# A change to a kernel

A Trainium2 kernel in raw Bass. Each change is traced through the code before it is run; then its result is given, and at the end why.

## The inputs

From the reference program:

~~~python
kernel_name = 'mk_perceiver_d1_seqx_r2_f9c0ec'
~~~

The reference program's inputs, by name, type and shape:

~~~text
x: float32 [2, 128, 512]
ctx_1024: float32 [2, 2048, 512]
mask_BxS2_bf0: bool [2, 2048]
L0_xattn_wq: float32 [512, 512]
L0_xattn_bq: float32 [512]
L0_xattn_wk: float32 [512, 512]
L0_xattn_bk: float32 [512]
L0_xattn_wv: float32 [512, 512]
L0_xattn_bv: float32 [512]
L0_xattn_wo: float32 [512, 512]
L0_xattn_bo: float32 [512]
L0_attn_Wq: float32 [512, 512]
L0_attn_bq: float32 [512]
L0_attn_Wk: float32 [512, 512]
L0_attn_bk: float32 [512]
L0_attn_Wv: float32 [512, 512]
L0_attn_bv: float32 [512]
L0_attn_Wo: float32 [512, 512]
L0_attn_bo: float32 [512]
L0_ffn_gate_w: float32 [8, 512]
L0_ffn_w1: float32 [8, 512, 512]
L0_ffn_b1: float32 [8, 512]
L0_ffn_w2: float32 [8, 512, 512]
L0_ffn_b2: float32 [8, 512]
L0_ffn_w3: float32 [8, 512, 512]
L0_ffn_b3: float32 [8, 512]
L0_ffn_sw1: float32 [512, 512]
L0_ffn_sb1: float32 [512]
L0_ffn_sw2: float32 [512, 512]
L0_ffn_sb2: float32 [512]
L0_ffn_sw3: float32 [512, 512]
L0_ffn_sb3: float32 [512]
~~~

## The kernel

This version passes the check below. Parts that the changes do not touch are left out, as marked.

~~~python
from contextlib import ExitStack
import concourse.bass as bass
from concourse import mybir
F32 = mybir.dt.float32
F32R = mybir.dt.float32r
U8 = mybir.dt.uint8
ALU = mybir.AluOpType
ACT = mybir.ActivationFunctionType
AX = mybir.AxisListType
P = 128
BANK = 512
B, T, D = 2, 128, 512
TOK = B * T
S2 = 2048
H, HD = 16, 32
IC = D // P
HPC = P // HD
# ... lines 18 to 20 left out
STAGES = 2 * B
HS = H // 2
OC = HS // HPC
HW = OC * P
CK = 256
NCH = S2 // CK
KT = S2 // P
PAIRS = HS // 2
STEPS = KT // 2
STAGE_STEPS = PAIRS * STEPS
UNITS = 2 * HS
# ... lines 32 to 37 left out
TB = 3
PTS = 3
PB = 4
KROWS = 3 * HD + 1
E = 8
NE = E + 1
GATE_STEPS = 3 + 6 * B
FC = 4
def perceiver_kernel(nc, x, ctxT, mask, xwT, xbias, awT, abias, rowbias, gateT,
                     w1, w3, w2, eb, eb2, out):
    q_dram = nc.dram_tensor("q_stack", [3 * HD, IC, HPC, TOK], F32, kind="Internal").ap()
    mask_dram = nc.dram_tensor("mask_row", [B, S2], F32, kind="Internal").ap()
    ctx = ExitStack()
    with ctx:
        def sb(name, shape, dt=F32, scope=ctx):
            return scope.enter_context(nc.sbuf_tensor(name, shape, dt))
        def sem(name):
            return ctx.enter_context(nc.semaphore(name))
        ident = sb("ident", [P, P])
        bias_x = sb("bias_x", [P, 3, IC])
        bias_a = sb("bias_a", [P, 3, IC])
        aT = sb("aT", [P, IC, TOK])
        stat = sb("stat", [P, B, 6])
        mv = sb("mv", [P, B, 2])
# ... lines 62 to 67 stand in the diff
        w_lo = sb("w_lo", [P, 2, IC, HW], F32R, proj)
        proj.close()
        wo_x = sb("wo_x", [P, IC, D])
        swq = sb("swq", [P, IC, D])
        x1 = sb("x1", [P, B, D])
        rb_x = sb("rb_x", [P, D])
        rb_a = sb("rb_a", [P, D])
        att = ExitStack()
        craw = sb("craw", [P, 2, IC, CK], F32, att)
        c_hi = sb("c_hi", [P, 2, IC, CK], F32R, att)
# ... lines 78 to 85 stand in the diff
        den = sb("den", [P, OC, 2, HPC], F32, att)
# ... lines 87 to 102 stand in the diff
        q_raw = prob[:, 3, 0:IC * TOK].rearrange("p (c t) -> p c t", c=IC)
        att.close()
        late = ExitStack()
        xn = sb("xn", [P, B, D], F32, late)
        xnT = sb("xnT", [P, IC, TOK], F32, late)
# ... lines 108 to 110 left out
        ebs = sb("ebs", [P, 2, NE, FC], F32, late)
        b2s = sb("b2s", [NE, D], F32, late)
# ... lines 113 to 116 left out
        comb = sb("comb", [P, B, NE], F32, late)
        combT = sb("combT", [NE, TOK], F32, late)
        silu = sb("silu", [P, 2, TOK], F32, late)
        gf = sb("gf", [P, 2, TOK], F32, late)
        g_hi = sb("g_hi", [P, 2, FC, TOK], F32R, late)
        g_lo = sb("g_lo", [P, 2, FC, TOK], F32R, late)
# ... lines 123 to 146 left out
        S = ctx.enter_context(nc.psum_tensor("S", [P, 4, BANK], F32))
        TP = ctx.enter_context(nc.psum_tensor("TP", [P, TB, BANK], F32))
        O = ctx.enter_context(nc.psum_tensor("O", [P, BANK], F32))
        mask_in, x_in, wq_in, bias_in = sem("mask_in"), sem("x_in"), sem("wq_in"), sem("bias_in")
        consts = sem("consts")
        ones_made = sem("ones_made")
        mask_made, mask_stored = sem("mask_made"), sem("mask_stored")
        ln_stat, ln_mv, ln_std, ln_rstd, ln_done = (sem(n) for n in ("ln_stat", "ln_mv", "ln_std", "ln_rstd", "ln_done"))
        xT_mm, xT_out = sem("xT_mm"), sem("xT_out")
        q_mm, q_made, q_hi_out, q_lo_out, q_stored = sem("q_mm"), sem("q_made"), sem("q_hi_out"), sem("q_lo_out"), sem("q_stored")
        wraw_in = [sem("wraw_in_k"), sem("wraw_in_v")]
        craw_in = [sem("craw_in_0"), sem("craw_in_1")]
        w_hi_made, w_made = sem("w_hi_made"), sem("w_made")
        c_hi_made, c01_made, c_made = sem("c_hi_made"), sem("c01_made"), sem("c_made")
        k_mm, k_hi_out, k_out = sem("k_mm"), sem("k_hi_out"), sem("k_out")
        k_stacked = [[sem(f"k_stacked_{g}_{n}") for n in range(2)] for g in range(HPC)]
        v_mm, v_hi_out, v_out = sem("v_mm"), sem("v_hi_out"), sem("v_out")
        q_stacked = sem("q_stacked")
# ... lines 165 to 171 stand in the diff
        sp_mm = sem("sp_mm")
        sq_out, sk_out, sv_out, causal_made = sem("sq_out"), sem("sk_out"), sem("sv_out"), sem("causal_made")
        ss_mm, ss_max, ss_exp, ss_rd, ss_normed, sT_mm, sT_out = (
            sem(n) for n in ("ss_mm", "ss_max", "ss_exp", "ss_rd", "ss_normed", "sT_mm", "sT_out"))
        so_mm, so_out, bo2_added, oproj2_mm, x2_done = (sem(n) for n in ("so_mm", "so_out", "bo2_added", "oproj2_mm", "x2_done"))
        x3_hi_made, x3_made = sem("x3_hi_made"), sem("x3_made")
        gate_mm, gate_step, gate_exp, combT_mm, combT_out, b2_mm, acc_step = (
            sem(n) for n in ("gate_mm", "gate_step", "gate_exp", "combT_mm", "combT_out", "b2_mm", "acc_step"))
        eraw_in = [sem(f"eraw_in_{n}") for n in ("w1", "w3", "w2")]
        e_hi_made, e_made = sem("e_hi_made"), sem("e_made")
        h_mm, silu_made, g_made, g_hi_made, g_split, y_mm = (
            sem(n) for n in ("h_mm", "silu_made", "g_made", "g_hi_made", "g_split", "y_mm"))
        out_stored = sem("out_stored")
        KST = 3 * 16
        QST = 2 * 16
        QSTORED = 3 * HPC * 16
        PROJ = [x for c in range(NCH - 2) for x in (("K", c), ("V", c))] + [
# ... lines 189 to 194 stand in the diff
            return ap.bitcast(F32)
        def all_stages(eng, first, stage):
            first()
            stage(0, False)
            with eng.Fori(1, STAGES - 1) as s:
                stage(s, False)
            stage(STAGES - 1, True)
        def all_experts(eng, expert):
            expert(0, 0, True, False)
            expert(1, 1, False, False)
            with eng.Fori(1, NE // 2) as k:
                expert(2 * k, 0, False, False)
                expert(2 * k + 1, 1, False, False)
            expert(NE - 1, 0, False, True)
        def e_hi(slot):
            return (e_hi0, e_hi1)[slot]
        def e_lo(slot):
            return (e_lo0, e_lo1)[slot]
# ... lines 213 to 221 left out
        def _(sp):
            def first():
                sp.dma_start(x_a, x.rearrange("b t d -> t b d")).then_inc(x_in, 16)
                sp.dma_start(wq_a, xwT[0]).then_inc(wq_in, 16)
                sp.dma_start(bias_x[:, :, :], xbias).then_inc(bias_in, 16)
                sp.dma_start(bias_a[:, :, :], abias).then_inc(bias_in, 16)
                sp.dma_start(mask_u, mask).then_inc(mask_in, 16)
                sp.wait_ge(mask_made, 5)
                sp.dma_start(mask_dram, f32(mask_r)).then_inc(mask_stored, 16)
                sp.wait_ge(q_lo_out, 2)
                for g in range(HPC):
                    for n, part in enumerate((q_hi, q_hi, q_lo)):
                        sp.dma_start(q_dram[n * HD:(n + 1) * HD, :, g, :],
                                     f32(part[g * HD:(g + 1) * HD])).then_inc(q_stored, 16)
                sp.wait_ge(mask_stored, 16)
                sp.wait_ge(q_stored, QSTORED)
            def stage(s, last):
                b, half = s // 2, s % 2
                for c in range(NCH):
                    if c == 0:
                        sp.wait_ge(s_mm, UNITS * s)
# ... lines 243 to 248 left out
                    if c % 2:
                        sp.wait_ge(k_hi_out, s * NCH + c + 1)
                        for g in range(HPC):
                            rows = slice(g * HD, (g + 1) * HD)
                            for at, part in ((0, 0), (2 * HD, 0), (HD, 1)):
                                if g == 0 and part == 1:
                                    sp.wait_ge(k_out, s * NCH + c + 1)
                                sp.dma_start(f32(kst[at:at + HD, :, g, (c - 1) * CK:(c + 1) * CK]),
                                             k_parts[c // 2 % 2][rows, part]).then_inc(k_stacked[g][c // 2 % 2], 16)
            all_stages(sp, first, stage)
            sp.wait_ge(v_mm, STAGES * NCH)
            sp.dma_start(wo_x[:, :, :], xwT[3]).then_inc(late_w[0], 16)
            sp.dma_start(x1[:, :, :], x.rearrange("b t d -> t b d")).then_inc(x1_in, 16)
            sp.dma_start(rb_x[:, :], rowbias[0].partition_broadcast(P)).then_inc(row_in, 16)
            sp.dma_start(rb_a[:, :], rowbias[1].partition_broadcast(P)).then_inc(row_in, 16)
            sp.dma_start(swq[:, :, :], awT[0]).then_inc(late_w[1], 16)
            sp.wait_ge(a_done, STAGES * OC)
            for n, (w, src) in enumerate(((swk, awT[1]), (swv, awT[2]), (swo, awT[3]))):
                sp.dma_start(w[:, :, :], src).then_inc(late_w[2 + n], 16)
            sp.dma_start(rb_v[:, :], rowbias[2].partition_broadcast(P)).then_inc(rb_v_in, 16)
            def ffn_small():
                sp.dma_start(gw[:, :, :], gateT).then_inc(ffn_small_in, 16)
                sp.dma_start(ebs[:, :, :, :], eb).then_inc(ffn_small_in, 16)
                sp.dma_start(b2s[:, :], eb2).then_inc(ffn_small_in, 16)
            def expert(e, slot, first_one, last_one):
                for k, w in enumerate((w1, w3, w2)):
                    if not first_one:
                        sp.wait_ge(e_made, 3 * e + k - 2)
                    sp.dma_start(eraw[:, k], w[e] if isinstance(e, int) else w[bass.ds(e, 1)].rearrange(
                        "e p c d -> (e p) c d")).then_inc(eraw_in[k], 16)
# ... lines 279 to 291 stand in the diff
                for n in range(2):
                    pool.wait_ge(w_hi_made, 2 * s + 3 + n)
                    nc.gpsimd.tensor_tensor(w_lo[:, n], wraw[:, n], f32(w_hi[:, n]), ALU.subtract).then_inc(w_made, 1)
                for c in range(2):
                    pool.wait_ge(c_hi_made, (s + 1) * NCH + c + 1)
                    nc.gpsimd.tensor_tensor(c_lo[:, c], craw[:, c], f32(c_hi[:, c]), ALU.subtract).then_inc(c01_made, 1)
            def constants():
                nc.gpsimd.memset(ident[:, :], 0.0).then_inc(consts, 1)
                nc.gpsimd.memset(epsc[:, :], EPS).then_inc(consts, 1)
# ... lines 301 to 306 stand in the diff
            pool.wait_ge(consts, 4)
            nc.gpsimd.affine_select(out=causal[:, :], in_=causal[:, :], compare_op=ALU.is_ge, fill=NEG,
                                    base=0, pattern=[[-1, T]], channel_multiplier=1).then_inc(consts, 1)
            for n in range(B * HPC):
                pool.wait_ge(ss_rd, n + 1)
                nc.gpsimd.tensor_tensor(sc_s[:, n], sc_s[:, n], srd[:, n, :].unsqueeze(2).to_broadcast([P, IC, T]),
# ... lines 313 to 320 stand in the diff
                                              stop=(ic == IC - 1 and n == 2))
                return mm
            def plain(out_ap, a, b):
                for ic in range(IC):
                    mm = nc.tensor.matmul(out_ap, a(ic), b(ic), start=(ic == 0), stop=(ic == IC - 1))
                return mm
            def transpose_x(n, src):
                for b in range(B):
                    pe.wait_ge(ln_done, B * n + b + 1)
                    for ic in range(IC):
                        mm = nc.tensor.transpose(TP[:, b, ic * P:(ic + 1) * P], src[:, b, ic * P:(ic + 1) * P],
                                                 ident[:, :])
                    mm.then_inc(xT_mm, 1)
            def first():
                pe.wait_ge(consts, 3)
# ... lines 336 to 339 left out
                for oc in range(IC):
                    mm = plain(S[:, oc // 2, (oc % 2) * TOK:(oc % 2 + 1) * TOK],
                               lambda ic: wq_a[:, ic, oc * P:(oc + 1) * P], lambda ic: xnT_a[:, ic, :])
                    if oc % 2:
                        mm.then_inc(q_mm, 1)
            def project_k(s, c):
# ... lines 346 to 350 left out
                for o in range(OC):
                    cols = slice(o * P, (o + 1) * P)
                    mm = products(TP[:, c % 2, o * CK:(o + 1) * CK],
                                  lambda ic: (w_hi[:, 0, ic, cols], w_lo[:, 0, ic, cols]),
                                  lambda ic: (c_hi[:, c % 2, ic, :], c_lo[:, c % 2, ic, :]))
                mm.then_inc(k_mm, 1)
            def project_v(s, c):
                bank = TP[:, 2, :] if c % 2 == 0 else O[:, :]
                if c >= 2:
                    pe.wait_ge(v_out, s * NCH + c - 1)
                if c == 1:
                    pe.wait_ge(o_out, s * PAIRS)
                for k in range(CK // P):
                    keys = slice(k * P, (k + 1) * P)
                    mm = products(bank[:, k * HW:(k + 1) * HW],
                                  lambda ic: (c_hi[:, c % 2, ic, keys], c_lo[:, c % 2, ic, keys]),
                                  lambda ic: (w_hi[:, 1, ic, :], w_lo[:, 1, ic, :]))
                mm.then_inc(v_mm, 1)
            def scores(s, u):
                h, half = unit(u)
                if u == 0:
                    pe.wait_ge(q_stacked, QST * (s + 1))
                    pe.wait_ge(o_normed, s)
                half_in, all_in = KST * (NCH // 4 * s + 1), KST * (NCH // 4) * (s + 1)
                for g, n, count in {0: [(0, 0, half_in), (0, 1, half_in)], 1: [(1, 0, half_in), (1, 1, half_in)],
                                    2: [(0, 0, all_in), (0, 1, all_in)], 3: [(1, 0, all_in), (1, 1, all_in)],
# ... lines 377 to 382 stand in the diff
                    keys = slice((2 * half + n) * BANK, (2 * half + n + 1) * BANK)
# ... lines 384 to 389 stand in the diff
                    pe.wait_ge(exp_done, UNITS * s + 4 * p + 4 * j // STEPS + 2)
                if g >= TB:
                    pe.wait_ge(pt_out, s * STAGE_STEPS + g - TB + 1)
                elif g == 0:
                    pe.wait_ge(k_out, (s + 1) * NCH)
                elif g == 2:
                    pe.wait_ge(v_out, s * NCH + NCH - 1)
                for k in range(2):
                    for hl in range(2):
                        kt = 2 * j + k
                        mm = nc.tensor.transpose(TP[:, g % TB, (2 * k + hl) * P:(2 * k + hl + 1) * P],
                                                 prob[:, (2 * p + hl) % 4, kt * P:(kt + 1) * P], ident[:, :])
                mm.then_inc(t_mm, 1)
            def times_v(s, g):
                p, j = g // STEPS, g % STEPS
                pe.wait_ge(pt_out, s * STAGE_STEPS + g + 1)
                if g == 0:
# ... lines 407 to 423 stand in the diff
                            times_v(s, g - LAG)
                        if g in SCORES_AT and g >= 2:
                            scores(s, SCORES_AT[g])
                        transposes(s, g)
                        if g < 2:
# ... lines 429 to 442 stand in the diff
                    pe.wait_ge(a_done, STAGES // B * OC)
                else:
                    pe.wait_ge(a_done, STAGES * OC)
                plain(S[:, 1 + b, :], lambda ic: aT[:, ic, b * T:(b + 1) * T], lambda ic: wo_x[:, ic, :]).then_inc(oproj_mm, 1)
# ... lines 447 to 449 left out
            for n, w in enumerate((swq, swk)):
                pe.wait_ge(late_w[1 + n], 16)
                for oc in range(IC):
                    mm = plain(S[:, 2 * n + oc // 2, (oc % 2) * TOK:(oc % 2 + 1) * TOK],
                               lambda ic: w[:, ic, oc * P:(oc + 1) * P], lambda ic: xnT[:, ic, :])
                    if oc % 2:
                        mm.then_inc(sp_mm, 1)
            def self_v(b):
                pe.wait_ge(late_w[3], 16)
                plain(TP[:, b, :], lambda ic: xnT[:, ic, b * T:(b + 1) * T], lambda ic: swv[:, ic, :]).then_inc(sp_mm, 1)
            def self_scores(n):
# ... lines 461 to 469 left out
                for oc in range(IC):
                    mm = nc.tensor.matmul(S[:, g, oc * T:(oc + 1) * T],
# ... lines 472 to 474 left out
                mm.then_inc(ss_mm, 1)
            def self_transposes(n):
# ... lines 477 to 481 left out
                for oc in range(IC):
                    mm = nc.tensor.transpose(TP[:, n % 2, oc * T:(oc + 1) * T], sc_s[:, n, oc, :], ident[:, :])
                mm.then_inc(sT_mm, 1)
            def self_times_v(n):
# ... lines 486 to 488 left out
                for oc in range(IC):
                    h = HPC * oc + g
                    mm = nc.tensor.matmul(out_bank[g * HD:(g + 1) * HD, oc * T:(oc + 1) * T],
                                          v_s[:, b, h * HD:(h + 1) * HD], pt_s[:, n % PTS, oc, :], start=True, stop=True)
                mm.then_inc(so_mm, 1)
            def self_oproj(b):
# ... lines 495 to 497 left out
                plain(S[:, b, :], lambda ic: a2T[:, ic, b * T:(b + 1) * T], lambda ic: swo[:, ic, :]).then_inc(oproj2_mm, 1)
# ... lines 499 to 513 left out
            def gate():
                pe.wait_ge(ffn_small_in, 48)
                pe.wait_ge(xT_out, 3 * B)
                for b in range(B):
                    mm = plain(TP[:, 2, b * E:(b + 1) * E], lambda ic: xnT[:, ic, b * T:(b + 1) * T], lambda ic: gw[:, ic, :])
                mm.then_inc(gate_mm, 1)
            def weights_transposed():
                pe.wait_ge(gate_step, GATE_STEPS)
                for b in range(B):
                    mm = nc.tensor.transpose(S[0:NE, 0, b * T:(b + 1) * T], comb[:, b, :], ident[:, :])
                mm.then_inc(combT_mm, 1)
            def second_biases():
                pe.wait_ge(combT_out, 1)
                for b in range(B):
                    mm = nc.tensor.matmul(S[:, B + b, :], combT[:, b * T:(b + 1) * T], b2s[:, :], start=True, stop=True)
                mm.then_inc(b2_mm, 1)
            def up(e, slot, f):
                if f == 0:
                    pe.wait_ge(e_made, 3 * e + 2)
                if not isinstance(e, int) or e > 0:
                    pe.wait_ge(g_made, FC * (e - 1) + f + 1)
# ... lines 535 to 540 left out
                        pe.wait_ge(gate_exp, B)
                for n in range(2):
                    cols = slice(f * P, (f + 1) * P)
                    mm = products(up_bank(f)[:, n * TOK:(n + 1) * TOK],
                                  lambda ic: (e_hi(slot)[:, n, ic, cols], e_lo(slot)[:, n, ic, cols]),
# ... lines 546 to 558 stand in the diff
                    if f == 2 and isinstance(e, int) and e == 1:
                        second_biases()
                    if f == 2 and not first_one:
                        down(e - 1, 1 - slot)
                    up(e, slot, f)
# ... lines 564 to 567 left out
                if last_one:
                    down(e, slot)
            all_experts(pe, expert)
        @block.scalar
        def _(act):
            def load_w(s):
                act.wait_ge(w_made, 2 * s)
                for n in range(2):
                    act.dma_start(wraw[:, n], xwT[1 + n][:, :, bass.ds((s % 2) * HW, HW)]).then_inc(wraw_in[n], 16)
# ... lines 577 to 581 left out
            def split_w(s, n):
                act.wait_ge(wraw_in[n], 16 * s + 16)
                nc.scalar.copy(w_hi[:, n], wraw[:, n]).then_inc(w_hi_made, 1)
            def split_c(s, c):
                act.wait_ge(craw_in[c % 2], 16 * (s * (NCH // 2) + c // 2 + 1))
                nc.scalar.copy(c_hi[:, c % 2], craw[:, c % 2]).then_inc(c_hi_made, 1)
            def first():
# ... lines 589 to 591 left out
                act.wait_ge(consts, 2)
                for b in range(B):
                    ln_sqrt(0, b)
                split_w(0, 0)
                split_w(0, 1)
                split_c(0, 0)
                split_c(0, 1)
                for n in range(2):
                    act.wait_ge(q_made, n + 1)
                    nc.scalar.copy(q_hi[:, 2 * n:2 * n + 2, :], q_raw[:, 2 * n:2 * n + 2, :]).then_inc(q_hi_out, 1)
            def exps(s, u):
                h, half = unit(u)
                act.wait_ge(nmx_made, s * UNITS + u + 1)
                if u == 0:
                    act.wait_ge(t_mm, s * STAGE_STEPS)
                elif u >= 8:
                    act.wait_ge(t_mm, s * STAGE_STEPS + (u // 4 - 1) * STEPS)
                at = slice(half * 2 * BANK, (half + 1) * 2 * BANK)
                one = (slice(None), h // HPC, half, slice(h % HPC, h % HPC + 1))
                nc.scalar.activation(prob[:, h % 4, at], S[:, 2 * (u % 2):2 * (u % 2) + 2, :].rearrange("p n k -> p (n k)"),
                                     ACT.Exp, bias=nmx[one], accum_out=den[one]).then_inc(exp_done, 1)
            def stage(s, last):
                for what, n in PROJ:
                    if what == "K":
                        if n + 2 < NCH or not last:
                            wait_chunk(act, s, n)
                            load_c(s + (n + 2) // NCH, (n + 2) % NCH)
                        if n == 1 and not last:
                            load_w(s + 1)
# ... lines 621 to 627 stand in the diff
                        exps(s, n)
                for g in range(STAGE_STEPS):
                    p, j = g // STEPS, g % STEPS
                    act.wait_ge(t_mm, s * STAGE_STEPS + g + 1)
                    if g >= PB:
                        act.wait_ge(pv_mm, s * STAGE_STEPS + g - PB + 1)
                    nc.scalar.copy(pt_hi[:, g % PB, :], TP[:, g % TB, :]).then_inc(pt_hi_out, 1)
                    if g in EXP_AT:
                        exps(s, EXP_AT[g])
                    if g == FAC_AT + 1:
                        act.wait_ge(fac_step, 5 * s + 2)
                        nc.scalar.activation(fac[:, :, :, :], fac[:, :, :, :], ACT.Exp).then_inc(fac_exp, 1)
# ... lines 640 to 647 left out
            def split_e(e, slot, k):
                act.wait_ge(eraw_in[k], 16 * e + 16)
                if not isinstance(e, int) or e >= 2:
                    if k < 2:
                        act.wait_ge(h_mm, FC * (e - 1))
                    else:
                        act.wait_ge(y_mm, B * (e - 1))
                nc.scalar.copy(e_hi(slot)[:, k], eraw[:, k]).then_inc(e_hi_made, 1)
            act.wait_ge(consts, 5)
            nc.scalar.copy(causal_r[:, :], causal[:, :]).then_inc(causal_made, 1)
            nc.scalar.copy(ident_r[:, :], ident[:, :]).then_inc(causal_made, 1)
# ... lines 659 to 676 left out
            for b in range(B):
                act.wait_ge(xT_mm, 2 * B + b + 1)
                nc.scalar.copy(x3_hi[:, :, b * T:(b + 1) * T], TP[:, b, :].rearrange("p (c t) -> p c t", c=IC)).then_inc(x3_hi_made, 1)
# ... lines 680 to 686 left out
            def expert(e, slot, first_one, last_one):
                for f in range(FC):
                    if f < 3 and not last_one and not (first_one and f < 2):
                        split_e(e + 1, 1 - slot, f)
                    act.wait_ge(h_mm, FC * e + f + 1)
                    act.wait_ge(ffn_small_in, 48)
                    nc.scalar.activation(silu[:, f % 2, :], up_bank(f)[:, 0:TOK], ACT.Silu,
                                         bias=ebs[:, 0, bass.ds(e, 1), f]).then_inc(silu_made, 1)
                    act.wait_ge(g_made, FC * e + f + 1)
                    if f == 0 and (not isinstance(e, int) or e >= 2):
                        act.wait_ge(y_mm, B * (e - 1))
                    nc.scalar.copy(g_hi[:, slot, f, :], gf[:, f % 2, :]).then_inc(g_hi_made, 1)
            all_experts(act, expert)
        @block.vector
        def _(dve):
            def layer_norm(n, b, src, dst):
                nc.vector.bn_stats(stat[:, b, :], src[:, b, :]).then_inc(ln_stat, 1)
# ... lines 704 to 708 left out
                nc.vector.tensor_scalar(dst[:, b, :], src[:, b, :], mv[:, b, 0:1], rstd[:, b:b + 1],
                                        ALU.subtract, ALU.mult).then_inc(ln_done, 1)
# ... lines 711 to 714 left out
            def split_w(s, n):
                dve.wait_ge(w_hi_made, 2 * s + n + 1)
                nc.vector.tensor_tensor(w_lo[:, n], wraw[:, n], f32(w_hi[:, n]), ALU.subtract).then_inc(w_made, 1)
            def split_c(s, c):
                dve.wait_ge(c_hi_made, s * NCH + c + 1)
                nc.vector.tensor_tensor(c_lo[:, c % 2], craw[:, c % 2], f32(c_hi[:, c % 2]), ALU.subtract).then_inc(c01_made if c < 2 else c_made, 1)
            def first():
                nc.vector.memset(f32(qst[3 * HD:KROWS, :, :, :]), 1.0).then_inc(ones_made, 1)
# ... lines 723 to 734 left out
                nc.vector.tensor_scalar(mask_nan[:, 0:1], mask_nan[:, 0:1], -3.0e38, 10.0, ALU.mult, ALU.mult).then_inc(mask_made, 1)
                dve.wait_ge(mask_made, 2)
                nc.vector.tensor_tensor(mask_nan[:, 1:2], mask_nan[:, 0:1], mask_nan[:, 0:1], ALU.subtract).then_inc(mask_made, 1)
                dve.wait_ge(mask_made, 3)
                nc.vector.tensor_scalar(mask_r, mask_u, NEG, mask_nan[:, 1:2], ALU.mult, ALU.add).then_inc(mask_made, 2)
                dve.wait_ge(bias_in, 32)
                for n in range(2):
                    dve.wait_ge(q_mm, n + 1)
                    for o in range(2):
                        oc = 2 * n + o
                        i = nc.vector.tensor_scalar(q_raw[:, oc, :], S[:, n, o * TOK:(o + 1) * TOK],
                                                    bias_x[:, 0, oc:oc + 1], SC, ALU.add, ALU.mult)
                    i.then_inc(q_made, 1)
                for n in range(2):
                    dve.wait_ge(q_hi_out, n + 1)
                    nc.vector.tensor_tensor(q_lo[:, 2 * n:2 * n + 2, :], q_raw[:, 2 * n:2 * n + 2, :],
                                            f32(q_hi[:, 2 * n:2 * n + 2, :]), ALU.subtract).then_inc(q_lo_out, 1)
                dve.wait_ge(mask_stored, 16)
            def maximum(s, u):
                h, half = unit(u)
                if u == 0:
                    dve.wait_ge(exp_done, UNITS * s)
                dve.wait_ge(s_mm, s * UNITS + u + 1)
                nc.vector.tensor_reduce(nmx[:, h // HPC, half, h % HPC:h % HPC + 1],
                                        S[:, 2 * (u % 2):2 * (u % 2) + 2, :].rearrange("p n k -> p (n k)"),
# ... lines 760 to 771 stand in the diff
                nc.vector.tensor_tensor(nmin[:, :, :], nmx[:, :, 0, :], nmx[:, :, 1, :], ALU.min).then_inc(fac_step, 1)
                dve.wait_ge(fac_step, 5 * s + 1)
                nc.vector.tensor_tensor(fac[:, :, :, :], nmin[:, :, :].unsqueeze(2).to_broadcast([P, OC, 2, HPC]),
                                        nmx[:, :, :, :], ALU.subtract).then_inc(fac_step, 1)
            def factors_end(s):
                dve.wait_ge(fac_exp, s + 1)
                nc.vector.tensor_tensor(den[:, :, :, :], den[:, :, :, :], fac[:, :, :, :], ALU.mult).then_inc(fac_step, 1)
                dve.wait_ge(fac_step, 5 * s + 3)
                nc.vector.tensor_tensor(dsum[:, :, :], den[:, :, 0, :], den[:, :, 1, :], ALU.add).then_inc(fac_step, 1)
                dve.wait_ge(fac_step, 5 * s + 4)
                nc.vector.reciprocal(nmin[:, :, :], dsum[:, :, :]).then_inc(fac_step, 1)
                dve.wait_ge(fac_step, 5 * s + 5)
# ... lines 784 to 793 stand in the diff
                    if what == "K":
                        dve.wait_ge(k_mm, s * NCH + n + 1)
                        part = [k_parts[n // 2 % 2][:, l, :, (n % 2) * CK:(n % 2 + 1) * CK] for l in range(2)]
                        if n % 2 == 0 and n >= 4:
                            for g in range(HPC):
                                dve.wait_ge(k_stacked[g][n // 2 % 2], KST * (s * (NCH // 4) + n // 4))
                        elif n == 0:
                            dve.wait_ge(t_mm, s * STAGE_STEPS)
                        for o in range(OC):
                            i = nc.vector.tensor_scalar(part[0][:, o].bitcast(F32R), TP[:, n % 2, o * CK:(o + 1) * CK],
                                                        bias_x[:, 1, bass.ds((s % 2) * OC + o, 1)], None, ALU.add)
                        i.then_inc(k_hi_out, 1)
                        dve.wait_ge(k_hi_out, s * NCH + n + 1)
                        for o in range(OC):
                            i = nc.vector.scalar_tensor_tensor(part[1][:, o].bitcast(F32R), TP[:, n % 2, o * CK:(o + 1) * CK],
                                                               bias_x[:, 1, bass.ds((s % 2) * OC + o, 1)],
                                                               part[0][:, o], ALU.add, ALU.subtract)
                        i.then_inc(k_out, 1)
# ... lines 812 to 824 stand in the diff
                        outputs_out(s, p - 1)
                    dve.wait_ge(pt_hi_out, s * STAGE_STEPS + g + 1)
                    nc.vector.tensor_tensor(pt_lo[:, g % PB, :], TP[:, g % TB, :], f32(pt_hi[:, g % PB, :]),
                                            ALU.subtract).then_inc(pt_out, 1)
                    if g in SCORES_AT:
                        maximum(s, SCORES_AT[g])
                    if g == FAC_AT:
                        factors_start(s)
                    if g == FAC_AT + 1:
                        factors_end(s)
# ... lines 835 to 848 stand in the diff
            dve.wait_ge(bo_added, 1)
            for b in range(B):
                dve.wait_ge(oproj_mm, b + 1)
                nc.vector.tensor_tensor(x1[:, b, :], S[:, 1 + b, :], x1[:, b, :], ALU.add).then_inc(x1_done, 1)
                dve.wait_ge(x1_done, b + 1)
                layer_norm(1, b, x1, xn)
            for b in range(B):
                transposed_out(1, b, xnT)
            nc.vector.tensor_tensor(x1[:, :, :], x1[:, :, :], rb_a[:, :].unsqueeze(1).to_broadcast([P, B, D]), ALU.add).then_inc(bo2_added, 1)
            def split_e(e, slot, k):
                dve.wait_ge(e_hi_made, 3 * e + k + 1)
                nc.vector.tensor_tensor(e_lo(slot)[:, k], eraw[:, k], f32(e_hi(slot)[:, k]), ALU.subtract).then_inc(e_made, 1)
            split_e(0, 0, 0)
            for n in range(2):
                dve.wait_ge(sp_mm, 1 + n)
                for o in range(2):
                    oc = 2 * n + o
                    i = nc.vector.tensor_scalar(q_s[:, oc, :], S[:, n, o * TOK:(o + 1) * TOK],
                                                bias_a[:, 0, oc:oc + 1], SC, ALU.add, ALU.mult)
                i.then_inc(sq_out, 1)
            split_e(0, 0, 1)
            def self_v(b):
# ... lines 871 to 873 left out
                nc.vector.tensor_tensor(v_s[:, b, :], TP[:, b, :], rb_v[:, :], ALU.add).then_inc(sv_out, 1)
# ... lines 875 to 881 left out
            def self_pt(n):
# ... lines 883 to 886 left out
                if n % HPC == HPC - 1:
                    b = n // HPC
                    dve.wait_ge(so_mm, HPC * (b + 1))
                    nc.vector.tensor_copy(a2T[:, :, b * T:(b + 1) * T],
                                          (TP[:, 2, :] if b == 0 else O[:, :]).rearrange("p (c t) -> p c t", c=IC)).then_inc(so_out, 1)
# ... lines 892 to 904 left out
            for b in range(B):
                dve.wait_ge(oproj2_mm, b + 1)
                nc.vector.tensor_tensor(x1[:, b, :], S[:, b, :], x1[:, b, :], ALU.add).then_inc(x2_done, 1)
                dve.wait_ge(x2_done, b + 1)
                layer_norm(2, b, x1, xn)
            for b in range(B):
                dve.wait_ge(x3_hi_made, b + 1)
                nc.vector.tensor_tensor(x3_lo[:, :, b * T:(b + 1) * T], TP[:, b, :].rearrange("p (c t) -> p c t", c=IC),
                                        f32(x3_hi[:, :, b * T:(b + 1) * T]), ALU.subtract).then_inc(x3_made, 1)
# ... lines 914 to 966 left out
def kernel(**inputs):
# ... lines 968 to 971 left out
    def rows(w):
        s = w.shape
        return np.swapaxes(w.reshape(s[:-2] + (IC, P, s[-1])), -3, -2)
    def cols(v):
# ... lines 976 to 1004 left out
~~~

## The check

Each version is built for the chip and then run in the instruction-level simulator with its race detector on. The run must end, and the outputs must be finite and agree with the reference within bounds. A version can fail by a data race, a semaphore race, a deadlock, NaN or inf, wrong values, a read of memory that it has not written, or a refusal by the build. The simulator fills memory that was never written with NaN and refuses most reads of bytes that still belong to an earlier tile. The race detector takes semaphore waits and drains, with what follows from them, as order. Queue order serves between TensorE's matmuls and transposes, except in the row-tile case below; on another engine it does not order a compute instruction's write after an earlier compute instruction's read, whatever the distance. It also counts as data races, when nothing orders them, two engines on one PSUM bank and 32-partition quadrant, reads included; two matmuls from different row tiles of one tiling mode into one bank and quadrant; and two Pool instructions in which different Q7 cores both read or both write the same 16 partitions, the cores being counted from each operand's start partition. A wait on an engine's compute instruction covers its earlier compute instructions. Most reads of SBUF or PSUM bytes last written under another tensor's name are refused, padding included.

## Change 1, to the kernel above

~~~diff
--- before.py
+++ after.py
@@ -62,6 +62,7 @@
         std = sb("std", [P, B])
         rstd = sb("rstd", [P, B])
         epsc = sb("epsc", [P, 1])
+        fold = sb("fold", [P, 2, P])
         proj = ExitStack()
         wraw = sb("wraw", [P, 2, IC, HW], F32, proj)
         w_hi = sb("w_hi", [P, 2, IC, HW], F32R, proj)
@@ -78,8 +79,7 @@
         c_lo = sb("c_lo", [P, 2, IC, CK], F32R, att)
         qst = sb("qst", [P, OC, HPC, T], F32R, att)
         kst = sb("kst", [P, OC, HPC, S2], F32R, att)
-        v_hi = sb("v_hi", [P, KT, HW], F32R, att)
-        v_lo = sb("v_lo", [P, KT, HW], F32R, att)
+        v_pk = sb("v_pk", [P, KT, HS, 2, HD], F32R, att)
         pt_hi = sb("pt_hi", [P, PB, BANK], F32R, att)
         pt_lo = sb("pt_lo", [P, PB, BANK], F32R, att)
         nmx = sb("nmx", [P, OC, 2, HPC], F32, att)
@@ -87,16 +87,16 @@
         fac = sb("fac", [P, OC, 2, HPC], F32, att)
         nmin = sb("nmin", [P, OC, HPC], F32, att)
         dsum = sb("dsum", [P, OC, HPC], F32, att)
-        oraw = sb("oraw", [P, OC, 2, T], F32, att)
+        oraw = sb("oraw", [P, PAIRS, 2, T], F32, att)
         prob = sb("prob", [P, 4, S2], F32, att)
         k_parts = [prob[:, 2 + n, :].rearrange("p (l o k) -> p l o k", l=2, o=OC) for n in range(2)]
-        fac_rep = prob[:, 0, 0:UNITS * HD].rearrange("p (u d) -> p u d", u=UNITS)
+        fac_rep = prob[:, 0, 0:2 * UNITS * HD].rearrange("p (a i l d) -> p a i l d", a=PAIRS, i=2, l=2)
         x_a = prob[:, 0, 0:B * D].rearrange("p (b d) -> p b d", b=B)
         xn_a = prob[:, 0, B * D:2 * B * D].rearrange("p (b d) -> p b d", b=B)
         xnT_a = prob[:, 1, 0:IC * TOK].rearrange("p (c t) -> p c t", c=IC)
         wq_a = prob[:, 2, 0:IC * D].rearrange("p (c d) -> p c d", c=IC)
         mask_u = aT[0:B, :, :].rearrange("p c t -> p (c t)").bitcast(U8)[:, 0:S2]
-        mask_r = v_lo[0:B, 0:S2 // HW, :].rearrange("p k d -> p (k d)")
+        mask_r = v_pk[0:B, 0:S2 // (2 * HW), :, :, :].rearrange("p k h n d -> p (k h n d)")
         mask_nan = sb("mask_nan", [B, 2], F32, att)
         q_hi = kst[:, 0, 0, 0:IC * TOK].rearrange("p (c t) -> p c t", c=IC)
         q_lo = kst[:, 0, 1, 0:IC * TOK].rearrange("p (c t) -> p c t", c=IC)
@@ -165,7 +165,8 @@
         s_mm, nmx_made, exp_done = sem("s_mm"), sem("nmx_made"), sem("exp_done")
         t_mm, pt_hi_out, pt_out, pv_mm, o_out = sem("t_mm"), sem("pt_hi_out"), sem("pt_out"), sem("pv_mm"), sem("o_out")
         fac_step, fac_exp, fac_made, rb_mm = sem("fac_step"), sem("fac_exp"), sem("fac_made"), sem("rb_mm")
-        o_normed, a_done = sem("o_normed"), sem("a_done")
+        o_normed, o_summed, fold_made, fold_mm, a_done = (
+            sem(n) for n in ("o_normed", "o_summed", "fold_made", "fold_mm", "a_done"))
         late_w = [sem(f"late_w{i}") for i in range(5)]
         x1_in, row_in, rb_v_in, ffn_small_in = sem("x1_in"), sem("row_in"), sem("rb_v_in"), sem("ffn_small_in")
         bo_added, oproj_mm, x1_done = sem("bo_added"), sem("oproj_mm"), sem("x1_done")
@@ -189,6 +190,7 @@
             ("K", NCH - 2), ("K", NCH - 1), ("V", NCH - 2), ("V", NCH - 1)]
         PROJ.insert(PROJ.index(("V", NCH // 2 + 1)) + 1, ("S", 0))
         PROJ.insert(PROJ.index(("K", NCH - 1)) + 1, ("S", 1))
+        PROJ.insert(PROJ.index(("V", 0)) + 1, ("fold", 0))
         def unit(u):
             return 2 * (u // 4) + u % 2, u % 4 // 2
         def f32(ap):
@@ -279,13 +281,15 @@
                 if first_one:
                     ffn_small()
             all_experts(sp, expert)
-            sp.wait_ge(acc_step, B * (NE + 1))
-            sp.dma_start(out.rearrange("b t d -> t b d"), x1[:, :, :]).then_inc(out_stored, 16)
-            sp.wait_ge(out_stored, 16)
+            for b in range(B):
+                sp.wait_ge(acc_step, B * NE + b + 1)
+                sp.dma_start(out[b], x1[:, b, :]).then_inc(out_stored, 16)
+            sp.wait_ge(out_stored, 16 * B)
         @block.gpsimd
         def _(pool):
             def first():
                 constants()
+                folding()
             def stage(s, last):
                 if last:
                     return
@@ -301,6 +305,15 @@
                 pool.wait_ge(consts, 2)
                 nc.gpsimd.affine_select(out=ident[:, :], in_=ident[:, :], compare_op=ALU.not_equal, fill=1.0,
                                         base=0, pattern=[[-1, P]], channel_multiplier=1).then_inc(consts, 1)
+            def folding():
+                nc.gpsimd.memset(fold[:, :, :], 0.0).then_inc(fold_made, 1)
+                pool.wait_ge(fold_made, 1)
+                pool.wait_ge(consts, 3)
+                for q in range(HPC):
+                    rows = slice(q * HD, (q + 1) * HD)
+                    for n in range(2):
+                        at = n * 2 * HD + q // 2 * HD
+                        nc.gpsimd.tensor_copy(fold[rows, n, at:at + HD], ident[rows, rows]).then_inc(fold_made, 1)
             all_stages(pool, first, stage)
             pool.wait_ge(a_done, STAGES * OC)
             nc.gpsimd.memset(causal[:, :], 0.0).then_inc(consts, 1)
@@ -313,8 +326,9 @@
                                         ALU.mult).then_inc(ss_normed, 1)
         @block.tensor
         def _(pe):
-            def products(out_ap, a, b):
+            def products(out_ap, a, b, ready=lambda ic: None):
                 for ic in range(IC):
+                    ready(ic)
                     (ah, al), (bh, bl) = a(ic), b(ic)
                     for n, (l, r) in enumerate(((ah, bh), (ah, bl), (al, bh))):
                         mm = nc.tensor.matmul(out_ap, l, r, start=(ic == 0 and n == 0),
@@ -377,6 +391,8 @@
                                     4: [(2, 0, all_in), (3, 0, all_in), (2, 1, half_in)],
                                     5: [(2, 1, all_in), (3, 1, all_in)]}.get(u, []):
                     pe.wait_ge(k_stacked[g][n], count)
+                if u == 1:
+                    pe.wait_ge(a_done, OC * s)
                 if u >= 2:
                     pe.wait_ge(exp_done, UNITS * s + u - 1)
                 for n in range(2):
@@ -384,6 +400,16 @@
                     mm = nc.tensor.matmul(S[:, 2 * (u % 2) + n, :], qst[0:KROWS, h // HPC, h % HPC, :],
                                           kst[0:KROWS, h // HPC, h % HPC, keys], start=True, stop=True)
                 mm.then_inc(s_mm, 1)
+            def fold_outputs(s):
+                if isinstance(s, int) and s == 0:
+                    return
+                pe.wait_ge(fold_made, 1 + 2 * HPC)
+                pe.wait_ge(o_summed, s)
+                for n in range(2):
+                    mm = nc.tensor.matmul(S[:, 2, 0:OC * T].rearrange("p (o t) -> p o t", o=OC), fold[:, n, :],
+                                          oraw[:, :, 0, :].rearrange("p (o n) t -> p n o t", n=2)[:, n],
+                                          start=(n == 0), stop=(n == 1))
+                mm.then_inc(fold_mm, 1)
             def transposes(s, g):
                 p, j = g // STEPS, g % STEPS
                 if j % (STEPS // 2) == 0:
@@ -407,17 +433,21 @@
                     pe.wait_ge(v_out, (s + 1) * NCH)
                 elif j == 0:
                     pe.wait_ge(o_out, s * PAIRS + p)
-                cols, half = slice((p // 2) * P, (p // 2 + 1) * P), j // (STEPS // 2)
+                half = j // (STEPS // 2)
                 for k in range(2):
                     kt, pc = 2 * j + k, slice(k * 2 * P, (k + 1) * 2 * P)
-                    for n, (l, r) in enumerate(((v_hi, pt_hi), (v_hi, pt_lo), (v_lo, pt_hi))):
-                        mm = nc.tensor.matmul(O[:, half * 2 * P:(half + 1) * 2 * P], l[:, kt, cols], r[:, g % PB, pc],
-                                              start=(kt % (KT // 2) == 0 and n == 0),
-                                              stop=(kt % (KT // 2) == KT // 2 - 1 and n == 2))
+                    for n, pt in enumerate((pt_hi, pt_lo)):
+                        mm = nc.tensor.matmul(O[:, half * 2 * P:(half + 1) * 2 * P],
+                                              v_pk[:, kt, 2 * p:2 * p + 2, :, :].rearrange("p h n d -> p (h n d)"),
+                                              pt[:, g % PB, pc], start=(kt % (KT // 2) == 0 and n == 0),
+                                              stop=(kt % (KT // 2) == KT // 2 - 1 and n == 1))
                 mm.then_inc(pv_mm, 1)
             def stage(s, last):
                 for what, n in PROJ:
-                    {"K": project_k, "V": project_v, "S": scores}[what](s, n)
+                    if what == "fold":
+                        fold_outputs(s)
+                    else:
+                        {"K": project_k, "V": project_v, "S": scores}[what](s, n)
                 for g in range(STAGE_STEPS + LAG):
                     if g < STAGE_STEPS:
                         if g % STEPS == LAG - 1 and g >= LAG:
@@ -429,14 +459,16 @@
                             scores(s, SCORES_AT[g])
                     if g == STAGE_STEPS:
                         pe.wait_ge(fac_made, s + 1)
-                        for n in range(2 * OC):
-                            mm = nc.tensor.matmul(S[:, 0, n * P:(n + 1) * P],
-                                                  fac_rep[:, n * HPC:(n + 1) * HPC, :].rearrange("p h d -> p (h d)"),
-                                                  ident[:, :], start=True, stop=True)
+                        for p in range(PAIRS):
+                            for i in range(2):
+                                mm = nc.tensor.matmul(S[:, p // 2, (2 * (p % 2) + i) * T:(2 * (p % 2) + i + 1) * T],
+                                                      fac_rep[:, p, i, :, :].rearrange("p l d -> p (l d)"),
+                                                      ident[:, :], start=True, stop=True)
                         mm.then_inc(rb_mm, 1)
                     if g >= LAG and (g >= STAGE_STEPS or g % STEPS != LAG - 1):
                         times_v(s, g - LAG)
             all_stages(pe, first, stage)
+            fold_outputs(STAGES)
             for b in range(B):
                 if b == 0:
                     pe.wait_ge(late_w[0], 16)
@@ -546,13 +578,15 @@
                                   lambda ic: (x3_hi[:, ic, :], x3_lo[:, ic, :]))
                 mm.then_inc(h_mm, 1)
             def down(e, slot):
-                pe.wait_ge(g_split, FC * e + FC)
                 pe.wait_ge(e_made, 3 * e + 3)
                 pe.wait_ge(acc_step, B * e)
+                def inner_ready(ic):
+                    pe.wait_ge(g_split, FC * e + ic + 1)
                 for b in range(B):
                     mm = products(S[:, 2 * slot + b, :],
                                   lambda ic: (g_hi[:, slot, ic, b * T:(b + 1) * T], g_lo[:, slot, ic, b * T:(b + 1) * T]),
-                                  lambda ic: (e_hi(slot)[:, 2, ic, :], e_lo(slot)[:, 2, ic, :]))
+                                  lambda ic: (e_hi(slot)[:, 2, ic, :], e_lo(slot)[:, 2, ic, :]),
+                                  *([inner_ready] if b == 0 else []))
                     mm.then_inc(y_mm, 1)
             def expert(e, slot, first_one, last_one):
                 for f in range(FC):
@@ -621,7 +655,8 @@
                     elif what == "V":
                         act.wait_ge(v_mm, s * NCH + n + 1)
                         src = TP[:, 2, :] if n % 2 == 0 else O[:, :]
-                        nc.scalar.copy(v_hi[:, 2 * n:2 * n + 2, :].rearrange("p k d -> p (k d)"), src).then_inc(v_hi_out, 1)
+                        nc.scalar.copy(v_pk[:, 2 * n:2 * n + 2, :, 0, :],
+                                       src.rearrange("p (k h d) -> p k h d", k=2, h=HS)).then_inc(v_hi_out, 1)
                         if n + 2 < NCH:
                             split_c(s, n + 2)
                     elif what == "S":
@@ -760,12 +795,10 @@
                                         AX.X, ALU.max, negate=True).then_inc(nmx_made, 1)
             def outputs_out(s, p):
                 dve.wait_ge(pv_mm, s * STAGE_STEPS + (p + 1) * STEPS)
-                if p == 0:
-                    dve.wait_ge(o_normed, s)
                 for hl in range(2):
-                    g = (2 * p + hl) % HPC
-                    i = nc.vector.tensor_copy(oraw[g * HD:(g + 1) * HD, p // 2, :, :],
-                                              O[g * HD:(g + 1) * HD, :].rearrange("p (i l t) -> p i l t", i=2, l=2)[:, :, hl, :])
+                    rows = slice(hl * 2 * HD, (hl + 1) * 2 * HD)
+                    i = nc.vector.tensor_copy(oraw[rows, p, :, :],
+                                              O[rows, :].rearrange("p (i l t) -> p i l t", i=2, l=2)[:, :, hl, :])
                 i.then_inc(o_out, 1)
             def factors_start(s):
                 dve.wait_ge(exp_done, UNITS * (s + 1))
@@ -784,10 +817,11 @@
                 dve.wait_ge(t_mm, s * STAGE_STEPS + (PAIRS - 1) * STEPS)
                 for o in range(OC):
                     for i in range(2):
-                        n = (2 * o + i) * HPC
-                        f = nc.vector.tensor_tensor(fac_rep[:, n:n + HPC, :],
-                                                    fac[:, o, i, :].unsqueeze(2).to_broadcast([P, HPC, HD]),
-                                                    nmin[:, o, :].unsqueeze(2).to_broadcast([P, HPC, HD]), ALU.mult)
+                        f = nc.vector.tensor_tensor(
+                            fac_rep[:, 2 * o:2 * o + 2, i, :, :],
+                            fac[:, o, i, :].rearrange("p (a l) -> p a l", l=2).unsqueeze(3).to_broadcast([P, 2, 2, 2 * HD]),
+                            nmin[:, o, :].rearrange("p (a l) -> p a l", l=2).unsqueeze(3).to_broadcast([P, 2, 2, 2 * HD]),
+                            ALU.mult)
                 f.then_inc(fac_made, 1)
             def stage(s, last):
                 for what, n in PROJ:
@@ -812,13 +846,14 @@
                     elif what == "V":
                         dve.wait_ge(v_hi_out, s * NCH + n + 1)
                         src = TP[:, 2, :] if n % 2 == 0 else O[:, :]
-                        nc.vector.tensor_tensor(v_lo[:, 2 * n:2 * n + 2, :].rearrange("p k d -> p (k d)"), src,
-                                                f32(v_hi[:, 2 * n:2 * n + 2, :]).rearrange("p k d -> p (k d)"),
-                                                ALU.subtract).then_inc(v_out, 1)
+                        nc.vector.tensor_tensor(v_pk[:, 2 * n:2 * n + 2, :, 1, :], src.rearrange("p (k h d) -> p k h d", k=2, h=HS),
+                                                f32(v_pk[:, 2 * n:2 * n + 2, :, 0, :]), ALU.subtract).then_inc(v_out, 1)
                         if n + 2 < NCH:
                             split_c(s, n + 2)
                     elif what == "S":
                         maximum(s, n)
+                    elif what == "fold":
+                        folded_out(s)
                 for g in range(STAGE_STEPS):
                     p, j = g // STEPS, g % STEPS
                     if j == LAG - 1 and p > 0:
@@ -835,14 +870,22 @@
                 outputs_out(s, PAIRS - 1)
                 dve.wait_ge(rb_mm, s + 1)
                 dve.wait_ge(o_out, (s + 1) * PAIRS)
-                nc.vector.tensor_tensor(oraw[:, :, :, :].rearrange("p o i t -> p (o i t)"), S[:, 0, :],
-                                        oraw[:, :, :, :].rearrange("p o i t -> p (o i t)"), ALU.mult).then_inc(o_normed, 1)
+                nc.vector.tensor_tensor(oraw[:, :, :, :].rearrange("p a i t -> p (a i t)"),
+                                        S[:, 0:2, :].rearrange("p n k -> p (n k)"),
+                                        oraw[:, :, :, :].rearrange("p a i t -> p (a i t)"), ALU.mult).then_inc(o_normed, 1)
                 dve.wait_ge(o_normed, s + 1)
+                nc.vector.tensor_tensor(oraw[:, :, 0, :], oraw[:, :, 0, :], oraw[:, :, 1, :], ALU.add).then_inc(o_summed, 1)
+            def folded_out(s):
+                if isinstance(s, int) and s == 0:
+                    return
+                half, b = (s + 1) % 2, (s - 1) // 2
+                dve.wait_ge(fold_mm, s)
                 for o in range(OC):
-                    nc.vector.scalar_tensor_tensor(aT[:, bass.ds((s % 2) * OC + o, 1), bass.ds((s // 2) * T, T)],
-                                                   oraw[:, o:o + 1, 0, :], bias_x[:, 2, bass.ds((s % 2) * OC + o, 1)],
-                                                   oraw[:, o:o + 1, 1, :], ALU.add, ALU.add).then_inc(a_done, 1)
+                    nc.vector.tensor_scalar(aT[:, bass.ds(half * OC + o, 1), bass.ds(b * T, T)],
+                                            S[:, 2, o * T:(o + 1) * T].unsqueeze(1), bias_x[:, 2, bass.ds(half * OC + o, 1)],
+                                            None, ALU.add).then_inc(a_done, 1)
             all_stages(dve, first, stage)
+            folded_out(STAGES)
             dve.wait_ge(x1_in, 16)
             dve.wait_ge(row_in, 32)
             nc.vector.tensor_tensor(x1[:, :, :], x1[:, :, :], rb_x[:, :].unsqueeze(1).to_broadcast([P, B, D]), ALU.add).then_inc(bo_added, 1)
~~~

### Trace

**Step 1. Hunks in order.**
- `fold` [128, 2, 128] F32 is added, 1 KiB per partition.
- `v_hi` and `v_lo` become one `v_pk` [P, 16, 8, 2, 32].
- `oraw` grows to [P, 4, 2, 128], `fac_rep` to 1024 elements of `prob[:, 0]`, and `mask_r` moves from `v_lo` to `v_pk`.
- New semaphores are `o_summed`, `fold_made` and `fold_mm`. `PROJ` gains ("fold", 0) after ("V", 0).
- The final store is split per batch.
- Pool gains `folding()`: a memset and eight 32-partition copies.
- PE: `products` gets `ready`; `scores` waits on `a_done` at u == 1; `fold_outputs` uses S bank 2; `times_v` does two matmuls; the `fac_rep` transposes fill S banks 0 and 1; `down` waits per ic.
- ACT writes its V copy into `v_pk[..., 0, :]`.
- DVE: `outputs_out` uses 64-row halves and loses its `o_normed` wait; the `fac_rep` layout changes; V low goes to `v_pk[..., 1, :]`; an add with `o_summed` and `folded_out` are new.

**Step 2. Space.** Base: ident 512, biases 96, aT 4096, stat to epsc 84, fold 1024, giving 5812 bytes. The proj region, reused by wo_x, swq, x1, rb_x and rb_a, takes 24576. att: c buffers 24576, qst 4096, kst 65536, v_pk 32768, pt 16384, prob 32768, oraw 4096, small ones 264, giving 180488. The sum is 210876, against about 208 KiB usable according to the Trainium skill's SBUF page. About 2 KiB remain, enough for small padding. The late region's declarations are partly left out.

**Step 3. Head layout.** For pair p the stationary operand is (h, n, d): head 0 high, head 0 low, head 1 high, head 1 low, 128 columns. `outputs_out` takes rows 0..63 with column block l=0 and rows 64..127 with l=1. In `fold`, row block q goes to column `n*64 + (q//2)*32`. For p = 2o+n, head hl belongs at (2n+hl)*32, which agrees, and high and low rows sum. The rearrange `(o n) -> n o` picks p = 2o+n. The values come out right.

**Step 4. Factors.** `fac[:, o, i]` as (a l) is head 2a+l, and pair 2o+a matches `fac_rep[:, 2o:2o+2, i]`. All shapes are [P, 2, 2, 64]. The transpose lands at flat S column p*256 + i*128, the same as `oraw` (a i t). Slot 0 of prob is free at t_mm = 32s+24, after pair 2.

**Step 5. Fold trips and banks.** s=0 returns on both engines. At s=1, half=(2)%2=0 and b=0; s=2 gives half 1, b 0; s=3 gives half 0, b 1; s=4 gives half 1, b 1. PE waits `o_summed` s, which DVE issues at the end of stage s-1, and DVE then waits `fold_mm` s. Neither waits on something later in its own queue. S bank 2 was last read by exps that `factors_start` covers with `exp_done`, before `o_summed`. Scores u=1 writes banks 2 and 3 only after `a_done` reaches 2s. Banks 0 and 1 are protected by `pe.wait_ge(o_normed, s)`.

**Step 6. The removed wait in outputs_out.** Could PE still read `oraw` when pair 0 overwrites it? DVE has passed `dve.wait_ge(fold_mm, s)` earlier in that stage, and fold_mm s implies o_summed s. That covers both the matmul reads and the older DVE accesses.

**Step 7. Store and down.** acc_step 18 and 19 for b=0 and 1 end at the old `B * (NE + 1)` = 20 only if the second value is B*NE+2 = 20; B*NE = 18, so the two waits are 19 and 20, correcting the first pair of numbers. Each store takes its own half of x1. `down` at b=0 ends on g_split FC*e+4, so b=1 is covered too.

**Step 8. mask_r.** It is now `v_pk[0:B, 0:4, :, :, :]`: partitions 0 and 1, kt 0..3, high and low parts. DVE writes it (mask_made 5) and SP issues `sp.dma_start(mask_dram, f32(mask_r)).then_inc(mask_stored, 16)`. The printed waits on `mask_stored` are SP's own and DVE's `dve.wait_ge(mask_stored, 16)` at the end of its first(). That was enough while the alias lay in `v_lo`, which only DVE overwrote.

Who writes these bytes next? In stage 0 at ("V", 0), ACT does `act.wait_ge(v_mm, s * NCH + n + 1)`, meaning v_mm >= 1, then copies into `v_pk[:, 0:2, :, 0, :]`. Partitions 0 and 1 of kt 0 and 1 overlap `mask_r`.

**Step 9. Is there another path from the DMA to that copy?** ACT's first() waits `q_made` 2, which follows the DVE mask write in queue, so the DVE write is ordered. It says nothing of the DMA's reads. v_mm 1 comes from PE's project_v(0, 0); for c=0 its printed body waits on neither v_out nor o_out. It needs w_lo and c_lo of chunks 0 and 1. The splits of stage 0 are not in DVE's printed tail of first(), so they sit in the left-out lines before the mask writes, hence before DVE's `mask_stored` wait. DVE's K 0 work does come after that wait, but neither PE's V 0 nor ACT's V 0 takes k_out or k_hi_out 1 in printed lines. SP waits for `mask_stored` after issuing, but ACT's first V copy needs no K stack from SP. Left-out pieces include `wait_chunk`, the start of ACT's first(), and the first lines of project_k; no printed line suggests a mask wait in them. The DMA read and the ACT write are therefore unordered. The DMA page makes the full completion semaphore the only ordering, so this is a finding.

**Step 10. Pool copies.** For q=1 the operands start at partition 32, so by the check's counting core 0 reads 32..47. The earlier full-height instructions are ordered by `fold_made` 1 and `consts` 3. The next Pool instruction is the w_lo subtract, where core 2 reads 32..47, after `pool.wait_ge(w_hi_made, 3)`. Only PE waits on the copies' `fold_made`, in stage 1, whereas w_hi_made 3 belongs to stage 0 of ACT. Nothing orders the copies before the subtract, which under the check's Pool clause is a second race.

**Step 11. Weighing.** Layout, fold arithmetic, banks and space hold. At least two unordered pairs remain: Pool's partial copies against its next full-height subtract, and the mask DMA read against ACT's first high V copy. Both are data races on the printed lines; hidden waits are the only doubt. The forecast is a data race reported early in the run, in the first stage.

Verdict before the run: it fails with a data race (chance of passing: 8 in 100).

### Result

The version failed with a data race.

~~~text
RaceCondition: Single-core race (core 0)
WRITE(v_pk) without proper synchronization with prior op READ(v_pk) that updates mask_stored to 16, but this WRITE only waited on mask_stored >= 0. The prior op is SDMA packets on HWDGE queue of SP (qSPDynamicHW) engines 0,1 (#5 on engine 0).
Prior Instruction I-58 :  SP DMACopy wait:S[mask_made]>=5 out=[dt.float32@mask_row_set:[[2048, 2], [1, 2048]]] in=[dt.float32@v_pk_set:[[8192, 2], [1, 2048]]] queue=qSPDynamicHW mode=Copy oob_is_err=True cce_op=AluOpType.bypass single_packet=False ant_dge_precooked=True  update:S[mask_stored]+=16
Current Instruction I-4045 : ACT TensorCopy wait:S[v_mm]>=1 out=[dt.float32r@v_pk_set:[[8192, 128], [64, 16], [1, 32]]] in=[dt.float32@TP_set+1024:[[1536, 128], [1, 512]]]  update:S[v_hi_out]++1
~~~

## Trying a fix

Step 9 found it: I-58, SP's DMA, reads `mask_r` in `v_pk`; I-4045, ACT's V copy, waited only `v_mm` 1, with `mask_stored` at 0. ACT needs `mask_stored` 16. Step 10's Pool copies likewise need `fold_made` 9 before Pool's next instruction.

~~~diff
--- before.py
+++ after.py
@@ -315,4 +315,5 @@
                         at = n * 2 * HD + q // 2 * HD
                         nc.gpsimd.tensor_copy(fold[rows, n, at:at + HD], ident[rows, rows]).then_inc(fold_made, 1)
+                pool.wait_ge(fold_made, 1 + 2 * HPC)
             all_stages(pool, first, stage)
             pool.wait_ge(a_done, STAGES * OC)
@@ -634,4 +635,5 @@
                     act.wait_ge(q_made, n + 1)
                     nc.scalar.copy(q_hi[:, 2 * n:2 * n + 2, :], q_raw[:, 2 * n:2 * n + 2, :]).then_inc(q_hi_out, 1)
+                act.wait_ge(mask_stored, 16)
             def exps(s, u):
                 h, half = unit(u)
~~~

ACT now enters stage 0 only after the mask DMA has landed, and SP issues that DMA without needing ACT's V work, so no cycle forms. Pool's memset and eight copies give exactly 9 before the full-height subtract. No space or increment changes. The remaining risk is a fault hidden behind the first, in the fold trips, the per-batch store or left-out lines; the printed orders there hold. Chance of passing: 84 in 100.

The patched version passed the check.

The run confirms that the patched version passes the check; it was not run on a chip. The ACT wait cures the reported fault. It stands before all of ACT's stage 0, which is earlier than the cure needs: placed just before the first V copy, it would order the same pair. No run tested the Pool wait alone, so its need is not proven.

## Why change 1 failed

The deciding rule is in the message and agrees with the DMA page of the Trainium skill: only the full completion count shows that a DMA has finished. Before the change `mask_r` lay in `v_lo`, which only DVE overwrote, behind its own `dve.wait_ge(mask_stored, 16)`. A chip has the same hazard, because a late DMA read would store V values as the mask. No chip run shows how often that happens.

The trace in hindsight. The forecast was right, and by the true cause. Steps 8 and 9 decided it. Step 7's "acc_step 18 and 19 for b=0 and 1" is false: `B * NE + b + 1` gives 19 and 20, as the same step then says.

Step 9 also says of `project_v(0, 0)` that it "needs w_lo and c_lo of chunks 0 and 1". Of `c_hi` and `c_lo`, its printed matmuls read only slot `c % 2` = 0, which is chunk 0, and the finding does not depend on this. Step 9 rested on left-out lines, among them the left-out `wait_chunk` and the left-out parts of `project_k` and ACT's `first()`. The result settles that no hidden wait orders the pair.

Step 10's Pool race was not reported. It likely stands in the failing version, which stopped at the mask race. The patched version has `pool.wait_ge(fold_made, 1 + 2 * HPC)`, a wait for 9, which orders the copies before the subtract.

To carry over. When a scratch view that a DMA reads moves into a buffer with a second writer, check that the next write of those bytes by each engine, not only by the old one, is ordered after the DMA's full completion count, by its own wait or through another engine that waited for it.
